# Moving the staging copies of finished node blocks from the Vector engine to the Scalar engine in a GNN message-passing kernel

A Trainium2 kernel in raw Bass, reviewed for correctness before it was run.

## The reference

~~~python
import numpy as np
import jax
import jax.numpy as jnp
def _softmax(x, axis=-1):
    return jax.nn.softmax(x, axis=axis)
def _gelu(x):
    return jax.nn.gelu(x, approximate=True)
def _silu(x):
    return jax.nn.silu(x)
def _sigmoid(x):
    return jax.nn.sigmoid(x)
def _layernorm(x, axis=-1, eps=1e-05):
    m = jnp.mean(x, axis=axis, keepdims=True)
    v = jnp.var(x, axis=axis, keepdims=True)
    return (x - m) / jnp.sqrt(v + eps)
def _scatter_add(tgt, idx, src, axis=0):
    return tgt.at[idx].add(src)
def _segment_sum(src, seg, n):
    return jax.ops.segment_sum(src, seg, n)
kernel_name = 'mk_gnn_resnorm_d1_gnn_r8_602edb'
def setup_inputs(seed: int=0):
    np.random.seed(seed)
    _w = jnp.asarray
    def _rec_inputs():
        import jax
        import jax.numpy as jnp
        _gk = jax.random.key(seed)
        x = -0.0003713 + 1 * jax.random.normal(jax.random.fold_in(_gk, 1), (6250, 128), jnp.float32)
        _s = jax.random.randint(jax.random.fold_in(_gk, 2), (50000,), 0, 6250, jnp.int32)
        _d = jax.random.randint(jax.random.fold_in(_gk, 3), (50000,), 0, 6250, jnp.int32)
        _loop = jnp.arange(6250, dtype=jnp.int32)
        src = jnp.concatenate([_s, _d, _loop])
        dst = jnp.concatenate([_d, _s, _loop])
        _o = jnp.argsort(dst, stable=True)
        src = src[_o]
        dst = dst[_o]
        edge_attr_64 = 0.000102155 + 1.00015 * jax.random.normal(jax.random.fold_in(_gk, 11), (106250, 64), jnp.float32)
        edge_weight = jax.random.uniform(jax.random.fold_in(_gk, 13), (106250,), jnp.float32, 0.0, 0.999999)
        return (x, src, dst, edge_attr_64, edge_weight)
    x, src, dst, edge_attr_64, edge_weight = _rec_inputs()
    def _L0_gnn_setup():
        import jax, jax.numpy as jnp
        import numpy as np
        N_NODES = 12500
        N_EDGES = 62500
        IN_CH = 128
        EDGE_CH = 64
        def _glorot(key, shape):
            fan_in, fan_out = (shape[0], shape[1])
            lim = (6.0 / (fan_in + fan_out)) ** 0.5
            return jax.random.uniform(key, shape, jnp.float32, -lim, lim)
        key = jax.random.key(seed)
        ks = jax.random.split(key, 14)
        x = jax.random.normal(ks[0], (N_NODES, IN_CH), jnp.float32)
        edge_index = jax.random.randint(ks[1], (2, N_EDGES), 0, N_NODES, jnp.int64)
        edge_attr = jax.random.normal(ks[2], (N_EDGES, EDGE_CH), jnp.float32)
        timestamps = jax.random.uniform(ks[3], (N_EDGES,), jnp.float32)
        We1 = _glorot(ks[4], (EDGE_CH, 2 * EDGE_CH))
        be1 = jnp.zeros((2 * EDGE_CH,), jnp.float32)
        We2 = _glorot(ks[5], (2 * EDGE_CH, IN_CH))
        be2 = jnp.zeros((IN_CH,), jnp.float32)
        Wt = _glorot(ks[6], (1, IN_CH))
        bt = jnp.zeros((IN_CH,), jnp.float32)
        Wn1 = _glorot(ks[7], (2 * IN_CH, IN_CH))
        bn1 = jnp.zeros((IN_CH,), jnp.float32)
        Wn2 = _glorot(ks[8], (IN_CH, IN_CH))
        bn2 = jnp.zeros((IN_CH,), jnp.float32)
        return {'x': x, 'edge_index': edge_index, 'edge_attr': edge_attr, 'timestamps': timestamps, 'We1': We1, 'be1': be1, 'We2': We2, 'be2': be2, 'Wt': Wt, 'bt': bt, 'Wn1': Wn1, 'bn1': bn1, 'Wn2': Wn2, 'bn2': bn2}
    _L0_gnn_all = _L0_gnn_setup()
    _L0_gnn_in = {k: v for k, v in _L0_gnn_all.items() if k in ('We1', 'be1', 'We2', 'be2', 'Wt', 'bt', 'Wn1', 'bn1', 'Wn2', 'bn2')}
    del _L0_gnn_all
    return {'x': x, 'src': src, 'dst': dst, 'edge_attr_64': edge_attr_64, 'edge_weight': edge_weight, 'L0_gnn_We1': _L0_gnn_in['We1'], 'L0_gnn_be1': _L0_gnn_in['be1'], 'L0_gnn_We2': _L0_gnn_in['We2'], 'L0_gnn_be2': _L0_gnn_in['be2'], 'L0_gnn_Wt': _L0_gnn_in['Wt'], 'L0_gnn_bt': _L0_gnn_in['bt'], 'L0_gnn_Wn1': _L0_gnn_in['Wn1'], 'L0_gnn_bn1': _L0_gnn_in['bn1'], 'L0_gnn_Wn2': _L0_gnn_in['Wn2'], 'L0_gnn_bn2': _L0_gnn_in['bn2']}
def reference(x, src, dst, edge_attr_64, edge_weight, L0_gnn_We1, L0_gnn_be1, L0_gnn_We2, L0_gnn_be2, L0_gnn_Wt, L0_gnn_bt, L0_gnn_Wn1, L0_gnn_bn1, L0_gnn_Wn2, L0_gnn_bn2):
    import jax
    import jax.numpy as jnp
    def _L0_gnn_ref(x, edge_index, edge_attr, timestamps, We1, be1, We2, be2, Wt, bt, Wn1, bn1, Wn2, bn2):
        import jax, jax.numpy as jnp
        import numpy as np
        N_NODES = 12500
        N_EDGES = 62500
        IN_CH = 128
        EDGE_CH = 64
        def _glorot(key, shape):
            fan_in, fan_out = (shape[0], shape[1])
            lim = (6.0 / (fan_in + fan_out)) ** 0.5
            return jax.random.uniform(key, shape, jnp.float32, -lim, lim)
        ts = timestamps[:, None]
        ef = jax.nn.relu(edge_attr @ We1 + be1) @ We2 + be2
        tw = jax.nn.sigmoid(ts @ Wt + bt)
        ef = ef * tw
        row, col = (edge_index[0], edge_index[1])
        combined = jnp.concatenate([x[row], ef], axis=1)
        msg = jax.nn.relu(combined @ Wn1 + bn1) @ Wn2 + bn2
        out = jax.ops.segment_sum(msg, col, num_segments=x.shape[0])
        return out + x
    edge_index = jnp.stack([src, dst])
    x = _layernorm(x + _L0_gnn_ref(x, edge_index, edge_attr_64, edge_weight, L0_gnn_We1, L0_gnn_be1, L0_gnn_We2, L0_gnn_be2, L0_gnn_Wt, L0_gnn_bt, L0_gnn_Wn1, L0_gnn_bn1, L0_gnn_Wn2, L0_gnn_bn2), axis=-1)
    return x
_drawn_inputs = setup_inputs
def setup_inputs(seed=0):
    import zlib
    import numpy as np
    out = dict(_drawn_inputs(seed))
    spreads = {'L0_gnn_be1': (0.0, 0.1),
     'L0_gnn_be2': (0.0, 0.1),
     'L0_gnn_bt': (0.0, 0.678),
     'L0_gnn_bn1': (0.0, 0.1),
     'L0_gnn_bn2': (0.0, 0.1)}
    factors = {'edge_weight': 8.0, 'L0_gnn_Wt': 7.903}
    for name, (base, spread) in spreads.items():
        noise = np.random.default_rng([zlib.crc32(name.encode()), seed]).standard_normal(out[name].shape)
        drawn = base * np.exp(spread * noise) if base else spread * noise
        out[name] = jnp.asarray(drawn.astype(out[name].dtype))
    for name, factor in factors.items():
        out[name] = (out[name] * factor).astype(out[name].dtype)
    return out
~~~

## The kernel before

This version passed the check below.

Parts that the change does not touch are left out, as marked.

~~~python
from contextlib import ExitStack
import concourse.bass as bass
from concourse import mybir
ALU = mybir.AluOpType
ACT = mybir.ActivationFunctionType
AX_X = mybir.AxisListType.X
F32 = mybir.dt.float32
BF16 = mybir.dt.bfloat16
I32 = mybir.dt.int32
DVE_ENGINE = mybir.EngineType.DVE
PE_ENGINE = mybir.EngineType.PE
ACT_ENGINE = mybir.EngineType.Activation
P = 128
TILES = 4
GE = TILES * P
SG = 4
SE = SG * GE
W = 64
EPS = 1e-5
NEWTON = 3
NEWTON_START = 0x5f375a86
RSTD_STEPS = 3 + 3 * NEWTON
BT = 4
XCH = 2
RING = 4
PAIR = 2
PE2 = PAIR * GE
EF_LAG, MSG_LAG, H_LAG, SUM_LAG, ADD_LAG, SUPER_LAG = 1, 2, 3, 3, 4, 6
RAW, RAW_BEFORE = 8, 4
ORDER = [0, 2, 1, 3]
SRC_AT = 7
PART = (6, PAIR * TILES - 6)
def gnn_kernel(nc, x, src, dst, edge_attr, edge_weight, We1, be1, We2, be2, Wt, bt, Wn1, bn1, Wn2, bn2, out):
    N, C = x.shape
    E, F = edge_attr.shape
    SUPERS = 1 + E // SE
    G = SUPERS * SG
    SHARED = SUPERS * SE - E
    PAIRS = G // PAIR
    BODY = 4
    SLOTS = PAIR * BODY
    TURNS = SUPERS // 2
    SPAN_TABLES = 4
    SUFFIX_STEPS = next(n for n in range(16) if 1 << n >= SUPERS)
    STEPS = PAIRS + SUPER_LAG - 1
    ROWS = [P, G - P]
    BN = BT * P
    FULL = N // BN
    LAST = N - FULL * BN
    BLOCKS = [(P, BT)] * FULL + [(LAST, 1)]
    CHUNKS = FULL // XCH
    JOBS = BLOCKS + [(P, BT)] * RAW_BEFORE
    ZERO = -(-(N + W) // len(BLOCKS))
# ... lines 54 to 56 left out
    table = nc.dram_tensor("node_table", (N, C), F32).ap()
    spans_dram = nc.dram_tensor("spans_dram", (G, 2), I32).ap()
    with ExitStack() as ctx:
        def sb(name, shape, dt=F32):
            return ctx.enter_context(nc.sbuf_tensor(name, shape, dt))
        def psum(name, shape):
            return ctx.enter_context(nc.psum_tensor(name, shape, F32))
        def sem(name):
            return ctx.enter_context(nc.semaphore(name))
# ... lines 66 to 168 left out
        class Room:
            def __init__(self, name, rows, n, at, free, bank, sums, counts, y, x_at):
                self.rows, self.bank, self.sums, self.counts, self.y, self.x_at = rows, bank, sums, counts, y, x_at
                self.at = at
# ... lines 173 to 190 left out
        table_blocks, table_last = by_block(table)
        def wait(eng, semaphore, value):
            if not (isinstance(value, int) and value <= 0):
                eng.wait_ge(semaphore, value)
# ... lines 195 to 215 left out
        def main_loop(eng, engine, step, finish, end, held):
# ... lines 217 to 229 left out
            with eng.Else():
                checked[engine] = True
                held.clear()
                held.update(before)
                for k in range(BODY):
                    step(1, k)
                    finish(1, k)
                held.clear()
                with eng.Fori(2, TURNS) as i:
                    for k in range(BODY):
                        step(i, k)
# ... lines 241 to 247 left out
        STAGE, TILE, Y, SCALE, ROWS_AT = 0, 1, 3, 0, 1
        def count_blocks(eng, name):
            blocks = eng.alloc_register(name)
            eng.reg_mov(blocks, 0)
            return blocks
        def lowest_of(engine, i):
            return nc.values_load(lowest[0:1, bass.ds(i * 2 - 2, 1)], engines=(engine,), min_val=0, max_val=N - 1)
        def finish_one(eng, blocks, low, work, last):
            b = eng.snap(blocks, min_val=0, max_val=FULL)
            with eng.If(low - b * BN >= BN):
                work(eng.snap(blocks, min_val=0, max_val=FULL - 1))
                if last:
                    eng.reg_add(blocks, blocks, 1)
        def widest_of(engine, m):
            return nc.values_load(widest[0:1, bass.ds(m, 1)], engines=(engine,), min_val=0, max_val=N - 1)
        def span_of(engine, g):
            return (nc.values_load(spans[0:1, bass.ds(g, 1), 0], engines=(engine,), min_val=0, max_val=N - 1),
                    nc.values_load(spans[0:1, bass.ds(g, 1), 1], engines=(engine,), min_val=0, max_val=N - 1))
        def least_of(engine, g):
            return nc.values_load_multi_w_load_instructions(
                spans[0:1, bass.ds(g, PAIR), 0], engines=(engine,), min_val=0, max_val=N - 1,
                skip_runtime_bounds_check_because="the least of the group's nodes, which the inputs bound")[1]
        def by_group(a):
            return [a[E - SE:E].rearrange("(g e) -> g e", e=GE),
# ... lines 272 to 281 left out
        N_WEIGHTS = len(loads_act) + len(loads_sp)
        @block.sync
        def _(sp):
# ... lines 285 to 287 left out
            def load_rows(tile, a, landed):
                last, first, second = by_group(a)
                for to, of in ((tile[0:SG, 0, :], last), (tile[SG:P, 0, :], first), (tile[0:ROWS[1], 1, :], second)):
                    sp.dma_start(to, of).then_inc(landed, 16)
            def load_edges(slot, start):
                sp.dma_start(ea[slot][:, :, :],
                             edge_attr[bass.ds(start, SE), :].rearrange("(g p j) f -> p g (j f)", p=P, j=TILES))\
                    .then_inc(ea_in[slot], 16)
            def load_weights_of(slot, start):
                sp.dma_start(ew[slot][:, :, :].rearrange("p g e -> p (g e)"),
                             edge_weight[bass.ds(start, SE)].rearrange("(a e) -> a e", a=1).to_broadcast([P, SE]))\
                    .then_inc(ew_in[slot], 16)
            def load_raw_e(n, a, b):
# ... lines 301 to 312 left out
            load_rows(dst_rows, dst, dst_in)
            for to, of in loads_sp:
                sp.dma_start(to, of).then_inc(weights_in, 16)
            for b, (rows, n) in enumerate(BLOCKS):
                sp.wait_ge(table_ready, b + 1)
# ... lines 318 to 327 left out
            sp.dma_start(spans[:, :, :], spans_dram.rearrange("(a g) k -> a g k", a=1)).then_inc(spans_in, 16)
            for to, of in loads_late:
                sp.dma_start(to, of).then_inc(late_in, 16)
            load_weights_of(1, 0)
            for m in range(2, SUPERS):
# ... lines 333 to 339 left out
        def _(pool):
# ... lines 341 to 347 left out
            def gather_rows(to, rows, index, landed):
                pool.indirect_dma_start(to, None, rows, bass.IndirectOffsetOnAxis(index, 0)).then_inc(landed, 16)
            for g in range(RAW):
                if g % 2 == 0 and g <= SG:
# ... lines 352 to 369 left out
        def _(act):
            for to, of in loads_first:
                act.dma_start(to, of).then_inc(wn1_in, 16)
            for to, of in loads_act:
                act.dma_start(to, of).then_inc(weights_in, 16)
            act.wait_ge(zero_ready, 1)
            nc.scalar.activation(shift[:, 0:1], zero_c[:, :], ACT.Sigmoid).then_inc(full.y_done, 1)
            def zero_counts(b):
                at = slice(b * ZERO, min(N + W, (b + 1) * ZERO))
                nc.scalar.activation(counts[:, at], zero_c[:, :].to_broadcast([P, at.stop - at.start]), ACT.Copy)\
                    .then_inc(tables_zero, 1)
            for b, (rows, n) in enumerate(JOBS):
                act.wait_ge(xT_ps, b + 1)
                wait(act, table_ps, b - (RING - 1))
                nc.scalar.activation(xT[:, b % RING, 0:n, 0:rows],
                                     xT_banks[b % 2].rearrange("p (t n) -> p t n", t=BT)[:, 0:n, 0:rows],
                                     ACT.Copy).then_inc(xT_ready, 1)
                if b < len(BLOCKS):
                    zero_counts(b)
            act.wait_ge(weights_in, 16 * N_WEIGHTS)
            blocks = count_blocks(act, "act_blocks")
            def copy_sums(g, k):
                act.wait_ge(sum_ps, g + 1)
                nc.scalar.activation(found[:, k % BODY, :, 0, :], pair_sums, ACT.Copy).then_inc(sums_ready, 1)
            def copy_last_sums(q):
                act.wait_ge(sum_ps, PAIRS + q)
                nc.scalar.activation(found[:, (PAIRS - 1) % BODY, q, 0, :], last_sums[q], ACT.Copy)\
                    .then_inc(sums_ready, 1)
            def relu(at):
                return nc.scalar.activation(at, at, ACT.Relu)
            def last_step(at):
                act.wait_ge(last_pre, 1)
                relu(h[:, at, :]).then_inc(last_h, 1)
                copy_sums(PAIRS - 2, PAIRS - 2)
                for t in range(TILES):
                    act.wait_ge(last_pre, 2 + t)
                    relu(h[:, at + 1, t * C:(t + 1) * C]).then_inc(last_h, 1)
                    if t == TILES // 2 - 1:
                        copy_last_sums(0)
                copy_last_sums(1)
            def copy_raw(n):
                act.wait_ge(raw_xT_ps, n + 1)
                nc.scalar.activation(raw_xT, raw_bank, ACT.Copy).then_inc(raw_xT_ready, 1)
            def step(i, k):
                s = i * BODY + k
                if s >= PAIRS + 2:
                    if s == PAIRS + 2:
                        last_step((PAIRS - 1) % BODY * PAIR)
                    return
                if live(i, k, ADD_LAG):
                    copy_sums(s - ADD_LAG, k - ADD_LAG)
                if TILE < k <= TILE + BT // 2 and 1 <= i < TURNS:
                    if k == TILE + 1:
                        low["now"] = lowest_of(ACT_ENGINE, i)
                    finish_one(act, blocks, low["now"], lambda b: copy_tiles((k - TILE - 1) * 2), False)
                if live(i, k, H_LAG):
                    g = s - H_LAG
                    at = g % BODY * PAIR
                    act.wait_ge(pre_ready, g + 1)
                    relu(h[:, at:at + PAIR, :].rearrange("p q e -> p (q e)")).then_inc(h_ready, 1)
                if live(i, k, 0):
                    act.wait_ge(eaT_ps, s + 1)
                    nc.scalar.activation(eaT[:, k % 2, :], psT[:, :], ACT.Copy).then_inc(eaT_ready, 1)
                if s < RAW - RAW_BEFORE - 1:
                    copy_raw(s)
                if s == 0:
                    act.wait_ge(table_out[0], 16 * RING)
                    relu_h1(s)
                if s == 1:
                    act.wait_ge(table_out[1], 16 * RING)
                if live(i, k, 0):
                    if s < BODY:
                        for n in ([], [0], [1], [2, 3])[s]:
                            weigh(n)
                    else:
                        weigh(s)
                    if s:
                        relu_h1(s)
                if s == RAW - RAW_BEFORE - 2:
                    copy_raw(s + 1)
            def weigh(s):
                if s % 2 == 0:
                    act.wait_ge(ew_in[s // 2 % 2], s // BODY * 16 + 16)
                wait(act, efw_ready, s - 1)
                nc.scalar.activation(
                    tw[:, s % 2, :].rearrange("c (o i m) -> c o i m", o=2, i=2),
                    ew[s // 2 % 2][:, s % 2 * PAIR:(s % 2 + 1) * PAIR, :]
                    .rearrange("c q (p i o) -> c o i (q p)", i=2, o=2),
                    ACT.Sigmoid, bias=bt_c[:, :], scale=wt_c[:, :]).then_inc(tw_ready, 1)
            def relu_h1(s):
                act.wait_ge(h1_ps, s + 1)
                nc.scalar.activation(h1[:, s % 2, :], psH[:, :, :].rearrange("p r e -> p (r e)"), ACT.Relu,
                                     bias=be1_c[:, :]).then_inc(h1_ready, 1)
            def copy_tiles(t):
                nc.scalar.activation(y_rows[:, t:t + 2, :].rearrange("p t c -> p (t c)"), y_ps, ACT.Copy)\
                    .then_inc(y_copied, 1)
            def make_rows(room, b, tiles):
                act.wait_ge(room.shift_ready, b + 1)
                act.nop(nofuse=True)
                for t in tiles:
                    nc.scalar.activation(room.x_at(b, t, 1).rearrange("p a c -> p (a c)"), room.y[:, t, :],
                                         ACT.Identity, bias=shift[:, t:t + 1], scale=rstd[:, t:t + 1])\
                        .then_inc(room.y_done, 1)
            def make_block(b):
                make_rows(full, b, range(BT))
                store_block(b)
            def store_block(b):
                act.wait_ge(full.y_done, b * BT + (BT + full.free))
                act.dma_start(out_blocks[:, bass.ds(b, 1), :], x_sb[:, bass.ds(b, 1), :]).then_inc(y_out, 16)
            def finish(i, k):
                if k == ROWS_AT and 2 <= i <= TURNS:
                    finish_one(act, blocks, low["now"], make_block, True)
            low = {}
            straight_line(act, step, finish)
            b = act.snap(blocks, min_val=0, max_val=FULL)
            with act.If(b < FULL):
                b = act.snap(blocks, min_val=0, max_val=FULL - 1)
                make_rows(full, b, range(BT // 2))
                store_block(b)
                with act.If(b < FULL - 1):
                    with act.Fori(b + 1, FULL) as b:
                        make_block(b)
            act.wait_ge(y_out, 16 * (FULL + 1))
        @block.tensor
        def _(pe):
            def transpose_ids(a, b):
                rows = ids_f[0:ROWS[b], a, b, :].rearrange("g (p j) -> g j p", j=TILES)
                for q, j in enumerate(ORDER):
                    mm = nc.tensor.transpose(ids_banks[a][b][:, q * P:q * P + ROWS[b]], rows[:, j, :],
                                             ident[0:ROWS[b], 0:ROWS[b]])
                mm.then_inc((src_ps, dst_ps)[a], 1)
            def transpose_x(b):
                rows, n = JOBS[b]
                if b >= len(BLOCKS):
                    pe.wait_ge(raw_in[b - len(BLOCKS)], 16 * TILES)
                elif b % XCH == 0:
                    pe.wait_ge(x_in[b // XCH], 16)
                wait(pe, xT_ready, b - 1)
                of = x_sb[0:rows, b, :] if b < len(BLOCKS) else raw_rows[b - len(BLOCKS)]
                for q in range(n):
                    mm = nc.tensor.transpose(xT_banks[b % 2][:, q * P:q * P + rows],
                                             of[:, q * C:(q + 1) * C], ident[0:rows, 0:rows])
                mm.then_inc(xT_ps, 1)
            def multiply_x(b):
                rows, n = JOBS[b]
                pe.wait_ge(xT_ready, b + 1)
                wait(pe, table_ready, b - 3)
                for q in range(n):
                    mm = nc.tensor.matmul(table_banks[b % 4][0:rows, q * P:(q + 1) * P], xT[:, b % RING, q, 0:rows],
                                          wn1[:, 0, :], start=True, stop=True)
                mm.then_inc(table_ps, 1)
            pe.wait_ge(ident_ready, 2)
            for b in range(2):
                transpose_x(b)
            pe.wait_ge(wn1_in, 32)
            for b in range(2):
                multiply_x(b)
# ... lines 527 to 536 left out
            pe.wait_ge(weights_in, 16 * N_WEIGHTS)
            blocks = count_blocks(pe, "pe_blocks")
            windows = pe.alloc_register("pe_windows")
            pe.reg_mov(windows, 0)
            def more_windows(m, s, k, wide):
                with pe.If(wide >= W):
                    wait(pe, efw_ready, upto(s - EF_LAG))
                    if isinstance(m, int) and m == SUPERS - 1:
                        pe.wait_ge(last_h, 1 + TILES)
# ... lines 546 to 560 left out
            def multiply_tile(rows, room, at, bank):
                nc.tensor.matmul(bank, room.sums[:, at], wn2[:, :], start=True, stop=False)
                return nc.tensor.matmul(bank, room.counts[:, at], bn2_all[:, :], start=False, stop=True)
            def node_tiles(b, t):
                if t == 0:
                    pe.wait_ge(staged, b * 2 + 2)
                    pe.nop(nofuse=True)
                for q in range(2):
# ... lines 569 to 579 left out
            def step(i, k):
# ... lines 581 to 583 left out
                raw = isinstance(i, int) and i == 0
                if k == TILE and not (isinstance(i, int) and not 1 <= i < TURNS):
                    low["now"] = lowest_of(PE_ENGINE, i)
                if raw and k == 3:
                    raw_product(3)
                    pe.wait_ge(late_in, 32)
                if live(i, k, 0):
                    wait(pe, eaT_ready, s)
                    if k % 2 == 0:
                        pe.wait_ge(ea_in[k // 2], i * 16 + 16)
# ... lines 594 to 608 left out
                if live(i, k, MSG_LAG):
# ... lines 610 to 615 left out
                    for q in range(PAIR):
                        for t in range(TILES):
                            of = slice((t * PAIR + q) * P, (t * PAIR + q + 1) * P)
                            mm = nc.tensor.matmul(psM[:, q, t * P:(t + 1) * P], efw[:, (k - MSG_LAG) % 2, of],
                                                  wn1[:, 1, :], start=True, stop=True)
                    mm.then_inc(msg_ps, 1)
# ... lines 622 to 650 left out
            def sums_step(i, k, s):
                if live(i, k, SUM_LAG) and not (isinstance(i, int) and s - SUM_LAG == PAIRS - 1):
                    pe.wait_ge(h_ready, s - SUM_LAG + 1)
                if TILE <= k < TILE + BT // 2 and not (isinstance(i, int) and not 1 <= i < TURNS):
                    finish_one(pe, blocks, low["now"], lambda b: node_tiles(b, (k - TILE) * 2), k > TILE)
                if live(i, k, SUM_LAG):
                    g = s - SUM_LAG
# ... lines 658 to 673 left out
            def multiply_counts():
# ... lines 675 to 677 left out
                with pe.If(b < FULL):
                    b = pe.snap(blocks, min_val=0, max_val=FULL - 1)
                    pe.wait_ge(staged, b * 2 + 1)
                    pe.nop(nofuse=True)
                    for t in range(BT):
# ... lines 683 to 688 left out
            def raw_transposes(n):
                pe.wait_ge(raw_in[RAW_BEFORE + n], 16 * TILES)
                wait(pe, raw_ready, n)
                for q in range(TILES):
                    mm = nc.tensor.transpose(raw_bank[:, q * P:(q + 1) * P],
# ... lines 694 to 703 left out
            def finish_all(b):
                pe.wait_ge(staged, b * 2 + 2)
                pe.nop(nofuse=True)
                for q in range(BT):
# ... lines 708 to 710 left out
            def end():
                if checked[PE_ENGINE]:
                    multiply_counts()
                pe.wait_ge(last_pre, 1 + TILES)
                pe.wait_ge(acc_added, G)
                nc.tensor.matmul(last.bank[0:LAST, 0:C], sums[:, FULL * BN:N], wn2[:, :], start=False, stop=True)\
                    .then_inc(last.y_ps, 1)
                b = pe.snap(blocks, min_val=0, max_val=FULL)
                with pe.If(b < FULL):
                    b = pe.snap(blocks, min_val=0, max_val=FULL - 1)
                    pe.wait_ge(staged, b * 2 + 2)
                    pe.nop(nofuse=True)
                    for t in range(BT):
                        nc.tensor.matmul(end_banks[t], staged_sums[:, t * P:(t + 1) * P], wn2[:, :],
                                         start=False, stop=True).then_inc(end_ps if t < BT - 1 else full.y_ps, 1)
                    with pe.If(b < FULL - 1):
                        with pe.Fori(b + 1, FULL) as b:
# ... lines 728 to 731 left out
        def _(dve):
# ... lines 733 to 775 left out
            def ids_part(b):
# ... lines 777 to 790 left out
                if b == 14:
# ... lines 792 to 796 left out
                    nc.vector.memset(ids_f[0:1, 1, 0, 0:SHARED], -1.0).then_inc(dst_moved, 2)
            nc.vector.memset(sums[:, :], 0.0).then_inc(tables_zero, 1)
            nc.vector.memset(mean_var[:, :, :], 1.0).then_inc(mean_var_ready, 1)
            dve.wait_ge(wn1_in, 32)
# ... lines 801 to 825 left out
            def more_windows(m, s, wide):
                with dve.If(wide >= W):
                    dve.wait_ge(acc_added, upto(s - ADD_LAG) * PAIR)
                    if isinstance(s, int) and s > PAIRS + 1:
                        dve.wait_ge(last_counted, 2 * PAIR)
                    for q in range(SG):
                        lo, hi = span_of(DVE_ENGINE, m * SG + q)
                        with dve.If(hi - lo >= W):
# ... lines 834 to 838 left out
                            with dve.Fori(lo + W, hi + 1, W) as at:
# ... lines 840 to 846 left out
                                dve.wait_ge(more_hits, n)
                                add_at(counts, at, hits_more[:, :]).then_inc(more_counted, 1)
                                dve.wait_ge(more_sum, n)
                                add_at(sums, at, psE[:, 0, 0:W]).then_inc(more_added, 1)
                                dve.wait_ge(more_moved, n)
                                dve.wait_ge(more_counted, n)
                                dve.wait_ge(more_added, n)
            ahead = {}
            def make_pre(to, of, rows):
                return nc.vector.tensor_tensor(to, of, rows, ALU.add)
            def hot(g, k, q):
                find_hits(onehot[:, (k - MSG_LAG) % 2, q * TILES:(q + 1) * TILES, :],
                          dst_e[:, bass.ds(g * PAIR + q, 1), :].rearrange("p a t -> p (a t)")).then_inc(onehot_ready, 1)
            def hits(g, k):
                dve.wait_ge(onehot_ready, (g + 1) * PAIR)
# ... lines 862 to 886 left out
            def step(i, k):
# ... lines 888 to 894 left out
                if isinstance(i, int) and s > PAIRS:
                    last_step(s)
                    return
                if live(i, k, ADD_LAG):
                    g = s - ADD_LAG
                    lows = ahead.pop(k) if k in ahead else least_of(DVE_ENGINE, g * PAIR)
                    dve.wait_ge(sums_ready, g + 1)
                    wait(dve, acc_added, g * PAIR)
                    add_found(lows[0], (k - ADD_LAG) % BODY, 0).then_inc(acc_added, 1)
                if live(i, k, MSG_LAG):
                    g = s - MSG_LAG
                    if isinstance(g, int) and g == 0:
                        dve.wait_ge(dst_e_ready, 2)
                    hot(g, k, 0)
                if live(i, k, ADD_LAG):
                    g = s - ADD_LAG
                    dve.wait_ge(acc_added, g * PAIR + 1)
                    add_found(lows[1], (k - ADD_LAG) % BODY, 1).then_inc(acc_added, 1)
                if live(i, k, MSG_LAG):
                    hot(s - MSG_LAG, k, 1)
# ... lines 915 to 932 left out
                if live(i, k, EF_LAG):
                    if isinstance(i, int) and s < ADD_LAG:
                        dve.wait_ge(tw_ready, s - EF_LAG + 1)
                    second_layer(s - EF_LAG, k)
                if isinstance(i, int) and s == 1:
                    add_raw_bias(1)
                    find_lowest()
                if k < BODY - 1 and live(i, k + 1, ADD_LAG):
                    ahead[k + 1] = least_of(DVE_ENGINE, (s + 1 - ADD_LAG) * PAIR)
            last_lows = {}
            def last_step(s):
                at = (PAIRS - 1) % BODY * PAIR
                if s == PAIRS + 1:
                    g = s - ADD_LAG
                    lows = least_of(DVE_ENGINE, g * PAIR)
                    for n in (PAIRS - 2, PAIRS - 1):
                        last_lows[n] = least_of(DVE_ENGINE, n * PAIR)
                    dve.wait_ge(sums_ready, g + 1)
                    for q in range(PAIR):
                        dve.wait_ge(acc_added, g * PAIR + q)
                        add_found(lows[q], g % BODY, q).then_inc(acc_added, 1)
                    dve.wait_ge(hits_ready, PAIRS)
                    for n in range(2 * PAIR):
                        if n == 0:
                            dve.wait_ge(acc_added, (g + 1) * PAIR)
                        else:
                            dve.wait_ge(last_counted, n)
                        g, q = PAIRS - 2 + n // PAIR, n % PAIR
                        add_at(counts, last_lows[g][q], found[:, g % BODY, q, 1, :]).then_inc(last_counted, 1)
                    if not checked[DVE_ENGINE]:
                        stage_first_counts()
# ... lines 964 to 976 left out
            def add_sums(g, q):
                dve.wait_ge(sums_ready, g + 1 if g < PAIRS - 1 else g + 1 + q)
                dve.wait_ge(acc_added, g * PAIR + q)
                add_at(sums, last_lows[g][q], found[:, g % BODY, q, 0, :]).then_inc(acc_added, 1)
            def pre_tile(at, t):
                of = slice(t * C, (t + 1) * C)
                dve.wait_ge(last_gather_in[1 + t], 16)
                make_pre(h[:, at, of], psM[:, 1, of], gathered[:, at, of]).then_inc(last_pre, 1)
            def add_raw_bias(n):
                dve.wait_ge(raw_ps, n + 1)
                add_bias(raw_rows[RAW_BEFORE + n], raw_bank).then_inc(raw_ready, 1)
            blocks = count_blocks(dve, "dve_blocks")
            def stage_one(b, to, of):
                nc.vector.tensor_copy(to.rearrange("c (t p) -> c t p", t=BT),
                                      of[:, bass.ds(b * BN, BN)].rearrange("c (p t) -> c t p", t=BT))\
                    .then_inc(staged, 1)
            def stage(b):
                stage_one(b, staged_counts, counts)
                stage_one(b, staged_sums, sums)
            def stage_first_counts():
                b = dve.snap(blocks, min_val=0, max_val=FULL)
                with dve.If(b < FULL):
                    dve.wait_ge(last_counted, 2 * PAIR)
                    dve.nop(nofuse=True)
                    stage_one(dve.snap(blocks, min_val=0, max_val=FULL - 1), staged_counts, counts)
            def make_y(room, b, n, product):
                nc.vector.scalar_tensor_tensor(room.y, room.x_at(b, 0, n), 2.0, product,
# ... lines 1004 to 1013 left out
                        .then_inc(room.moments_ready, 1)
                dve.wait_ge(room.moments_ready, b * n + n)
            def start_scale(room, b, at):
                nc.vector.tensor_scalar(var[0:room.rows, at], mean_var[0:room.rows, at, 1], EPS, None, ALU.add)\
                    .then_inc(room.rstd_step, 1)
                dve.wait_ge(room.rstd_step, b * RSTD_STEPS + 1)
                nc.vector.tensor_scalar(bits[0:room.rows, at], var[0:room.rows, at].bitcast(I32), 1, None,
                                        ALU.logical_shift_right).then_inc(room.rstd_step, 1)
                dve.wait_ge(room.rstd_step, b * RSTD_STEPS + 2)
                nc.vector.tensor_scalar(rstd[0:room.rows, at].bitcast(I32), bits[0:room.rows, at], -1.0,
                                        float(NEWTON_START), ALU.mult, ALU.add).then_inc(room.rstd_step, 1)
            def newton(room, b, at, n):
                before = b * RSTD_STEPS + (3 + 3 * n)
                to, own, x = half[0:room.rows, at], rstd[0:room.rows, at], var[0:room.rows, at]
                dve.wait_ge(room.rstd_step, before)
                nc.vector.tensor_tensor(to, own, x, ALU.mult).then_inc(room.rstd_step, 1)
                dve.wait_ge(room.rstd_step, before + 1)
                nc.vector.scalar_tensor_tensor(to, to, -0.5, own, ALU.mult, ALU.mult).then_inc(room.rstd_step, 1)
                dve.wait_ge(room.rstd_step, before + 2)
                nc.vector.scalar_tensor_tensor(own, to, 1.5, own, ALU.add, ALU.mult).then_inc(room.rstd_step, 1)
            def find_shift(room, b, at):
                dve.wait_ge(room.rstd_step, b * RSTD_STEPS + RSTD_STEPS)
                nc.vector.scalar_tensor_tensor(shift[0:room.rows, at], mean_var[0:room.rows, at, 0], -1.0,
                                               rstd[0:room.rows, at], ALU.mult, ALU.mult).then_inc(room.shift_ready, 1)
            def scale(room, b, at):
                start_scale(room, b, at)
                for m in range(NEWTON):
                    newton(room, b, at, m)
                find_shift(room, b, at)
            def make_row(room, b, t):
                nc.vector.tensor_scalar(room.x_at(b, t, 1), room.y[:, t:t + 1, :],
                                        rstd[0:room.rows, room.at][:, t:t + 1], shift[0:room.rows, room.at][:, t:t + 1],
                                        ALU.mult, ALU.add).then_inc(room.y_done, 1)
            def block_y(b):
                dve.wait_ge(y_copied, b * 2 + 2)
                dve.nop(nofuse=True)
                make_y(full, b, BT, y_rows)
            def block_scale(b):
                moments(full, b, BT)
                scale(full, b, full.at)
            low = {}
            def finish(i, k):
                if k == SCALE and not (isinstance(i, int) and not 2 <= i <= TURNS):
                    finish_one(dve, blocks, lowest_of(DVE_ENGINE, i - 1), block_scale, True)
                if k == STAGE and not (isinstance(i, int) and not 1 <= i < TURNS):
                    wait(dve, acc_added, i * SLOTS - SLOTS)
                    low["now"] = lowest_of(DVE_ENGINE, i)
                    finish_one(dve, blocks, low["now"], stage, False)
                if k == Y and not (isinstance(i, int) and not 1 <= i < TURNS):
                    finish_one(dve, blocks, low["now"], block_y, False)
            def y_of(b):
                dve.wait_ge(full.y_ps, b + 1)
                dve.nop(nofuse=True)
                make_y(full, b, BT, tiled(full.bank[:, :]))
            def end_tile(b, t):
                return nc.vector.scalar_tensor_tensor(full.y[:, t:t + 1, :], full.x_at(b, t, 1), 2.0,
                                                      tiled(end_banks[t]), ALU.mult, ALU.add)
            def last_y():
                dve.wait_ge(last.y_ps, 1)
                make_y(last, 0, 1, tiled(last.bank[0:LAST, 0:C]))
                moments(last, 0, 1)
            def finish_all(b):
                stage(b)
                y_of(b)
                moments(full, b, BT)
                scale(full, b, full.at)
            def end():
                dve.wait_ge(acc_added, G)
                b = dve.snap(blocks, min_val=0, max_val=FULL)
                with dve.If(b < FULL):
                    b = dve.snap(blocks, min_val=0, max_val=FULL - 1)
                    stage_one(b, staged_sums, sums)
                    last_y()
                    for t in range(BT + 1):
                        if t < BT - 1:
                            dve.wait_ge(end_ps, t + 1)
                            end_tile(b, t).then_inc(end_y, 1)
                        elif t == BT - 1:
                            dve.wait_ge(full.y_ps, b + 1)
                            dve.nop(nofuse=True)
                            end_tile(b, t).then_inc(full.y_ready, 1)
                        if t == BT:
                            dve.wait_ge(full.y_ready, b + 1)
                            dve.nop(nofuse=True)
                        elif t:
                            dve.wait_ge(end_y, t)
                        if t:
                            nc.vector.bn_stats(full.stats[:, t - 1, :], full.y[:, t - 1, :]).then_inc(full.stats_ready, 1)
                    moments(full, b, BT)
                    scale(full, b, slice(0, BT + 1))
                    dve.wait_ge(full.shift_ready, b + 1)
                    dve.nop(nofuse=True)
                    make_row(last, 0, 0)
# ... lines 1107 to 1119 left out
_INS = ['x', 'src', 'dst', 'edge_attr_64', 'edge_weight', 'L0_gnn_We1', 'L0_gnn_be1', 'L0_gnn_We2', 'L0_gnn_be2',
        'L0_gnn_Wt', 'L0_gnn_bt', 'L0_gnn_Wn1', 'L0_gnn_bn1', 'L0_gnn_Wn2', 'L0_gnn_bn2']
_OUT = ((6250, 128), 'float32')
def kernel(**inputs):
# ... lines 1124 to 1126 left out
    from concourse.bass_utils import run_bass_kernel_spmd as _run
    nc = _bacc.Bacc("TRN2", target_bir_lowering=False, num_devices=1)
    arrays, args = {}, []
    for name in _INS:
        a = _np.ascontiguousarray(inputs[name])
        arrays[f"in_{name}"] = a
        args.append(nc.dram_tensor(f"in_{name}", a.shape, _mybir.dt.from_np(a.dtype), kind="ExternalInput").ap())
    shape, dtype = _OUT
    args.append(nc.dram_tensor("out_y", shape, _mybir.dt.from_np(_np.dtype(dtype)), kind="ExternalOutput").ap())
# ... lines 1136 to 1139 left out
~~~

## The change

The change takes the two copies that stage a finished block of the sums and counts tables off the Vector engine and gives them to the Scalar engine. Early in each turn the Scalar engine waits until the pair that follows the finished range has been added. It then reads the lowest node still open and, if the next block lies wholly below it, copies the block into `staged_counts` and `staged_sums`. Because the bound is now read earlier in the turn, the previous turn's bound is kept as `low["before"]` for the row-writing step. The Vector engine, which carries the adds, one-hot builds and normalisation, is relieved of that work.

~~~diff
--- before.py
+++ after.py
@@ -418,10 +418,8 @@
                     return
                 if live(i, k, ADD_LAG):
                     copy_sums(s - ADD_LAG, k - ADD_LAG)
                 if TILE < k <= TILE + BT // 2 and 1 <= i < TURNS:
-                    if k == TILE + 1:
-                        low["now"] = lowest_of(ACT_ENGINE, i)
                     finish_one(act, blocks, low["now"], lambda b: copy_tiles((k - TILE - 1) * 2), False)
                 if live(i, k, H_LAG):
                     g = s - H_LAG
                     at = g % BODY * PAIR
@@ -475,11 +473,22 @@
                 store_block(b)
             def store_block(b):
                 act.wait_ge(full.y_done, b * BT + (BT + full.free))
                 act.dma_start(out_blocks[:, bass.ds(b, 1), :], x_sb[:, bass.ds(b, 1), :]).then_inc(y_out, 16)
+            def stage(b):
+                for to, of in ((staged_counts, counts), (staged_sums, sums)):
+                    nc.scalar.activation(to.rearrange("c (t p) -> c t p", t=BT),
+                                         of[:, bass.ds(b * BN, BN)].rearrange("c (p t) -> c t p", t=BT), ACT.Copy)\
+                        .then_inc(staged, 1)
             def finish(i, k):
+                if k == STAGE and 1 <= i <= TURNS:
+                    low["before"] = low.get("now")
+                if k == STAGE and 1 <= i < TURNS:
+                    act.wait_ge(acc_added, (i * BODY - ADD_LAG + 1) * PAIR)
+                    low["now"] = lowest_of(ACT_ENGINE, i)
+                    finish_one(act, blocks, low["now"], stage, False)
                 if k == ROWS_AT and 2 <= i <= TURNS:
-                    finish_one(act, blocks, low["now"], make_block, True)
+                    finish_one(act, blocks, low["before"], make_block, True)
             low = {}
             straight_line(act, step, finish)
             b = act.snap(blocks, min_val=0, max_val=FULL)
             with act.If(b < FULL):
@@ -1055,11 +1064,9 @@
             def finish(i, k):
                 if k == SCALE and not (isinstance(i, int) and not 2 <= i <= TURNS):
                     finish_one(dve, blocks, lowest_of(DVE_ENGINE, i - 1), block_scale, True)
                 if k == STAGE and not (isinstance(i, int) and not 1 <= i < TURNS):
-                    wait(dve, acc_added, i * SLOTS - SLOTS)
                     low["now"] = lowest_of(DVE_ENGINE, i)
-                    finish_one(dve, blocks, low["now"], stage, False)
                 if k == Y and not (isinstance(i, int) and not 1 <= i < TURNS):
                     finish_one(dve, blocks, low["now"], block_y, False)
             def y_of(b):
                 dve.wait_ge(full.y_ps, b + 1)
~~~

## The check

The check is the build for the chip, then a run in the instruction-level simulator with its race detector on. The run must end, and the outputs must be finite and agree with the reference within bounds. The ways it can end:

A. it passes
B. a data race: two accesses to the same memory (SBUF, PSUM or DRAM) that nothing orders, a PSUM bank conflict among them
C. a semaphore race: a wait that different increments can meet, or an increment or clear that is not ordered with a wait and can change what the wait sees
D. deadlock or hang: instructions wait on each other for ever, whether the build finds the cycle, the simulator stops, or the run times out
E. NaN or inf turns up in an output or on the way
F. wrong values: finite, but they differ from the reference by more than the check allows
G. a read of memory that was never written or still holds another tile's data, or an access out of bounds
H. the build refuses the kernel: no space, an operand or instruction that the hardware rules do not allow, or a check of the builder such as low-precision accumulation
I. the chip stops the program with an error

## The review, before the run

**Sizes.** SE = 2048, SUPERS = 52, G = 208, PAIRS = 104, TURNS = 26, BN = 512, FULL = 12. Edges average 17 per node, so `lowest[2i-2]` is about (2i-3)·120.5 nodes. Block b first qualifies near turns 4, 6, 8, 10 or 11, 13, 15, 17, 19, 21, 23, 25 for b = 0..10. Block 11 would need turn 27, so it is left to `end()`.

**Tables against the new reader: safe.** ACT waits for `acc_added` ≥ (4i-3)·2 = 8(i-1)+2, which is both adds of pair 4i-4. All earlier pairs are therefore in. The wide-window work for super 2i-3 appears to sit at the start of that DVE step (its body is partly omitted), so it is covered as well. Later adds start at or above `low`, and the block read lies below it.

**Read of `lowest`: safe.** The first load follows `acc_added` ≥ 2, which DVE reaches at step 4. `find_lowest()` runs at step 1.

**Deadlock: none found.** The awaited adds need `sums_ready`, which `copy_sums` raises earlier in the same ACT step. DVE waits on nothing that ACT issues after this point.

**Overwriting the staged buffers in the loop: safe.** PE reads them at k = 1 and 2. At k = 3 ACT's `copy_sums` waits for the `sum_ps` that PE raises after `node_tiles(b, 2)`.

**Engine rules: safe.** The Copy activation uses the same access patterns that DVE's `stage_one` uses.

**The block counter: not safe.** On DVE, SCALE and STAGE are both 0. `block_scale` ran first with `last=True` and advanced `blocks`, so `stage` saw the new block. On ACT, `blocks` advances only in `finish_one(act, blocks, low["before"], make_block, True)` at ROWS_AT = 1. The new `finish_one(act, blocks, low["now"], stage, False)` runs at k = 0, one step earlier.

Take block 0. At turn 4, k = 0, it is staged and `staged` becomes 2. At turn 5, k = 0, `blocks` is still 0 and the bound is still at least 512, so block 0 is staged again and `staged` becomes 4. Only at turn 5, k = 1, does `blocks` become 1.

Blocks 0 to 9 are each staged twice. Block 10, staged at turn 25, is staged once because STAGE requires `i < TURNS`. `staged` reaches about 10·4 + 2 = 42 where the consumers expect 22.

**Effect inside the loop.** The repeated copy writes the same final data. From block 1 on, PE's `pe.wait_ge(staged, b * 2 + 2)` is already met and orders nothing. PE is still held by `pe.wait_ge(h_ready, s - SUM_LAG + 1)`, which precedes `node_tiles` in `sums_step`. That increment comes from ACT's step (i,1), after the staging at (i,0). ScalarE's queue is strict FIFO according to the Trainium skill's PSUM page, so the order survives by accident. Blocks lie at least two turns apart, so the wrong block is never staged.

**Effect at the end: least trust here.** DVE still stages block 11. In `end()` it waits `acc_added` ≥ G and then issues `stage_one(b, staged_sums, sums)`. PE also waits `acc_added` ≥ G, multiplies the last partial tile, and then waits `staged` ≥ 11·2 + 2 = 24. With `staged` at 42 or more that wait passes at once.

PE then reads `staged_sums[:, t * P:(t + 1) * P]` while DVE writes the same bytes, and no other semaphore stands between them. `multiply_counts` has the same fault: its wait for 23 is already met while `stage_first_counts` writes `staged_counts`. Without a detector PE could use block 10's stale sums and the last full block could be wrong. With it on, the unordered SBUF write and read is reported first.

**Semaphore race: less likely.** ACT and DVE now both raise `staged`, but ACT's last increment precedes DVE's through `y_copied` and `sums_ready`. The count is deterministic, merely too high.

Chances: A 4%, B 82%, C 7%, D 1%, E 0.5%, F 3%, G 1%, H 1%, I 0.5%.

Forecast: B

## The result

The version failed with a data race.

~~~text
RaceCondition: Single-core race (core 0)
READ(staged_own) without proper synchronization with prior op WRITE(staged_own) which is DVE instruction #1032, but this READ is only synchronized with DVE instructions through #1031.
Prior Instruction I-19987 : DVE TensorCopy out=[dt.float32@staged_own_set:[[1536, 128], [1, 512]]] in=[dt.float32@acc_set:R[DVE_tmp_19992][[12628, 128], [1, 4], [4, 128]]]  update:S[staged]++1
Current Instruction I-11845 :  PE Matmult out=[dt.float32@psM_set:[[1024, 128], [1, 128]]] in=[dt.float32@wn2_set:[[128, 128], [1, 128]], dt.float32@staged_own_set:[[1536, 128], [1, 128]]] start_tensor_calc=False stop_tensor_calc=True tile_size=(128, 128) tile_position=(0, 0)  update:S[end_ps]++1
~~~

## The repair

A later version passed the same check. Against the failing version:

~~~diff
--- before.py
+++ after.py
@@ -382,18 +382,19 @@
                 act.wait_ge(xT_ps, b + 1)
                 wait(act, table_ps, b - (RING - 1))
                 nc.scalar.activation(xT[:, b % RING, 0:n, 0:rows],
                                      xT_banks[b % 2].rearrange("p (t n) -> p t n", t=BT)[:, 0:n, 0:rows],
                                      ACT.Copy).then_inc(xT_ready, 1)
                 if b < len(BLOCKS):
                     zero_counts(b)
             act.wait_ge(weights_in, 16 * N_WEIGHTS)
             blocks = count_blocks(act, "act_blocks")
+            act_staged = count_blocks(act, "act_staged")
             def copy_sums(g, k):
                 act.wait_ge(sum_ps, g + 1)
                 nc.scalar.activation(found[:, k % BODY, :, 0, :], pair_sums, ACT.Copy).then_inc(sums_ready, 1)
             def copy_last_sums(q):
                 act.wait_ge(sum_ps, PAIRS + q)
                 nc.scalar.activation(found[:, (PAIRS - 1) % BODY, q, 0, :], last_sums[q], ACT.Copy)\
                     .then_inc(sums_ready, 1)
             def relu(at):
                 return nc.scalar.activation(at, at, ACT.Relu)
@@ -479,19 +480,19 @@
                     nc.scalar.activation(to.rearrange("c (t p) -> c t p", t=BT),
                                          of[:, bass.ds(b * BN, BN)].rearrange("c (p t) -> c t p", t=BT), ACT.Copy)\
                         .then_inc(staged, 1)
             def finish(i, k):
                 if k == STAGE and 1 <= i <= TURNS:
                     low["before"] = low.get("now")
                 if k == STAGE and 1 <= i < TURNS:
                     act.wait_ge(acc_added, (i * BODY - ADD_LAG + 1) * PAIR)
                     low["now"] = lowest_of(ACT_ENGINE, i)
-                    finish_one(act, blocks, low["now"], stage, False)
+                    finish_one(act, act_staged, low["now"], stage, True)
                 if k == ROWS_AT and 2 <= i <= TURNS:
                     finish_one(act, blocks, low["before"], make_block, True)
             low = {}
             straight_line(act, step, finish)
             b = act.snap(blocks, min_val=0, max_val=FULL)
             with act.If(b < FULL):
                 b = act.snap(blocks, min_val=0, max_val=FULL - 1)
                 make_rows(full, b, range(BT // 2))
                 store_block(b)
~~~

## Which parts matter

Each of these was run through the same check:

- only the part of the repair at lines 391 to 391 (from `def copy_sums(g, k):`) of the failing version: failed with a data race, as before

## Why

**The fault.** The staging copies moved to ScalarE, but the block counter they now use advances at a different point of the turn from the one VectorE used.

On VectorE, `SCALE` and `STAGE` are both 0. `finish_one(dve, blocks, lowest_of(DVE_ENGINE, i - 1), block_scale, True)` ran first and advanced `blocks`. The staging line after it then saw the next block, so each block was staged once.

On ScalarE, `blocks` advances only in `finish_one(act, blocks, low["before"], make_block, True)`, at `k == ROWS_AT`, which is 1. The new line `finish_one(act, blocks, low["now"], stage, False)` runs at `k == STAGE`, which is 0, and passes `False`.

Blocks become ready at least two turns apart by the review's estimate, so a block first staged at turn i, k = 0, is still the current block at turn i+1, k = 0. The bound has not fallen, so the block is staged again. The counter moves one step later. Only a block first staged at the last staging turn escapes.

**The arithmetic.** Each call of `stage` raises `staged` by 2. If n blocks finish in the loop, the consumers expect `staged` to be 2n. At that spacing the code gives at least 4(n-1) + 2 = 4n - 2. The tail waits for `b * 2 + 2` with b = n, and 4n - 2 ≥ 2n + 2 for every n ≥ 2. From two blocks on, that wait is already met before VectorE stages the next block.

**The message.** After `dve.wait_ge(acc_added, G)`, VectorE issues `stage_one(b, staged_sums, sums)`. The reported write matches it: a TensorCopy of 512 elements per partition out of `acc_set` at a register offset, which raises `staged`.

TensorE also waits `acc_added` ≥ G, passes `pe.wait_ge(staged, b * 2 + 2)` at once, and issues `nc.tensor.matmul(end_banks[t], staged_sums[:, t * P:(t + 1) * P], wn2[:, :],`. The reported read has `wn2_set`, `start_tensor_calc=False` and `end_ps`, so it is one of the first BT - 1 of these.

"only synchronized with DVE instructions through #1031" fits the `acc_added` wait. That wait orders TensorE after the last add, and the staging copy is the next VectorE operation in `end()`. The instruction numbers were not counted out here.

**The repair.** There are two lines, and both belong to it. `act_staged = count_blocks(act, "act_staged")` gives staging its own counter. `finish_one(act, act_staged, low["now"], stage, True)` uses that counter and advances it in the same conditional that stages.

Each block is then staged once, `staged` is 2n after the loop, and 2n + 2 can be reached only through VectorE's own two copies. This cures the ordering; it does not silence the check.

The run with only the counter's allocation failed as before, so an unused counter does not cure the race. The use line alone was not run; it names a variable that would not exist.

**Not settled.** The printed result gives neither n nor the final value of `staged`. It shows the race on the sums only. Whether TensorE's read of `staged_counts` in `multiply_counts` was also unordered is open, because part of that path is left out.

## On a chip

It would probably do harm on a chip: the Trainium skill's "Trainium Architecture — The Big Picture" says engines run in parallel and are ordered only by semaphores, and the one meant to order these two is met too early. By the code, TensorE could multiply the previous block's sums, or partly overwritten ones, and give a wrong block of output. No run on a chip is shown.

## The review in hindsight

The forecast was right. The deciding step was to ask where each engine's `blocks` advances relative to staging: "On ACT, `blocks` advances only in `finish_one(act, blocks, low["before"], make_block, True)` at ROWS_AT = 1." From there the review carried the surplus in `staged` to the tail. It named the same TensorE matmul and VectorE copy that the tool reported.

One claim went further than its evidence: "`multiply_counts` has the same fault: its wait for 23 is already met while `stage_first_counts` writes `staged_counts`." The wait is indeed weakened. But where `checked` is not set, `stage_first_counts` is issued before the last adds, and TensorE may be ordered behind it by other waits, such as those on `last_h`. Those chains were not followed, and part of them is left out. The report shows only the sums.

The figures 42 and 24 rest on an average of edges per node. The bound 4n - 2 ≥ 2n + 2 for n ≥ 2 gives the same conclusion without the exact count: it needs only that blocks become ready at least two turns apart, that two or more finish in the loop and that a full block is left to `end()`.

## What to carry to other kernels

When work moves to another engine, check where that engine's own loop counter advances relative to the moved work, not only where the work sits in the turn. If the counter lags, the work can repeat, and rewriting identical data can look harmless while each repeat still raises a semaphore. Recount every increment against every later wait, the tail included: a surplus can let a wait pass before the producer it was meant to order.
